# A change to a kernel

A Trainium2 kernel in raw Bass. Each change is traced through the code before it is run; then its result is given, and at the end why.

## The inputs

From the reference program:

~~~python
kernel_name = 'mk_flamingo_gated_d1_seqx_r8_c08eb0'
~~~

The reference program's inputs, by name, type and shape:

~~~text
x: float32 [64, 64, 128]
ctx_512: float32 [64, 64, 64]
g_xattn: float32 [1]
g_ffn: float32 [1]
L0_xattn_Wq: float32 [128, 128]
L0_xattn_bq: float32 [128]
L0_xattn_Wk: float32 [64, 128]
L0_xattn_bk: float32 [128]
L0_xattn_Wv: float32 [64, 128]
L0_xattn_bv: float32 [128]
L0_ffn_Wr: float32 [128, 8]
L0_ffn_br: float32 [8]
L0_ffn_W1: float32 [8, 128, 512]
L0_ffn_W2: float32 [8, 512, 128]
~~~

## The kernel

This version passes the check below. Parts that the changes do not touch are left out, as marked.

~~~python
from contextlib import ExitStack
import concourse.bass as bass
from concourse import mybir
P = 128
F32 = mybir.dt.float32
BF16 = mybir.dt.bfloat16
I32 = mybir.dt.int32
ALU = mybir.AluOpType
ACT = mybir.ActivationFunctionType
AX = mybir.AxisListType
LN_EPS = 1e-5
GT = 4
# ... lines 13 to 18 left out
SHIFT, RSTD, SCALE, TOKEN, ROW = 128, 129, 130, 131, 132
def after(eng, s, g, each=1):
    if g >= 0:
        eng.wait_ge(s, (g + 1) * each)
def attention_moe(nc, x, ctx_in, g_xattn, g_ffn, Wq, bq, Wk, bk, Wv, bv, Wr, br, W1, W2, out):
    B, S, D = x.shape
    KD = ctx_in.shape[2]
    KA = KD + 1
    E, _, F = W1.shape
# ... lines 28 to 30 left out
    XW = E + D
    VW = XW + 1
    N = B * S
    TILES = N // P
    NG = TILES // GT
    FC = F // P
    H = P // 2
    FULL = (N - E * (P - 1)) // P + 1
    HALVES = (N - FULL * P + E * (H - 1)) // H
    PAIRS = HALVES - HALVES // 2
# ... lines 41 to 51 stand in the diff
    BATCH_AT = {first: i for i, (_, first, _) in enumerate(BATCHES)}
# ... lines 53 to 61 stand in the diff
    assert (FULL, HALVES) == (25, 21) and PAIRS == PAIRED + 1
    assert D == P and S == 64 and KD == 64 and GT * P == 512 and NG == 8 and F == 512
    assert (E - 1) * REGION // P + 1 < 256
# ... lines 65 to 69 left out
    with ExitStack() as stack:
# ... lines 71 to 74 left out
        def bank(name, n=1):
            return stack.enter_context(nc.psum_tensor(name, [P, n, 512], F32))
        x_all = sb("x_all", [P, TILES, XW])
# ... lines 78 to 82 left out
        wvg_sb = sb("wvg_sb", [KA, VW])
# ... lines 84 to 90 left out
        before = sb("before", [P, P], BF16)
# ... lines 92 to 103 left out
        rows = sb("rows", [P, TILES, E + ROW])
# ... lines 105 to 110 left out
        ctxT = [sb(f"ctxT_{i}", [KA, GT // 2, 2, 2, S]) for i in range(3)]
# ... lines 112 to 114 left out
        probsT = [sb(f"probsT_{i}", [P, GT // 2, P]) for i in range(2)]
        values = [sb(f"values_{i}", [P, GT, VW]) for i in range(2)]
        inv_sum = sb("inv_sum", [P, 2, GT // 2, 1])
# ... lines 118 to 135 left out
        weights_at = sb("weights_at", [1, FULL + HALVES], I32)
        tile_at = sb("tile_at", [1, FULL + HALVES], I32)
        counts = sb("counts", [1, E])
        count_up = [sb(f"count_up_{s}", [1, E], I32) for s in range(len(STAGES))]
# ... lines 140 to 143 left out
        taken = [sb(f"taken_{s}", [1, E + 1]) for s in range(len(STAGES))]
# ... lines 145 to 165 left out
        tok = [sb(f"tok_{j}", [P, ROW]) for j in range(FFN_TILES)]
        tokn = [sb(f"tokn_{i}", [P, D]) for i in range(2)]
        toknT = [sb(f"toknT_{i}", [P, P]) for i in range(DEEP)]
        w1_now = [sb(f"w1_now_{i}", [P, F]) for i in range(DEEP)]
# ... lines 170 to 187 stand in the diff
        wvgT_ps, wvgr_ps = banks_o[:, 1, 0:KA], banks_o[0:KA, 1, P:P + E]
        repeats_ps = bank_s[:, 0:STAGE_TILES[LAST_STAGE][1] - STAGE_TILES[LAST_STAGE][0]]
        tT_ps = bank_x[:, 0:P]
        h_ps = [bank_q, banks_v[:, 0, :], banks_v[:, 1, :], bank_p]
        y_ps = [banks_o[:, 0, 0:D], banks_o[:, 1, 0:D]]
# ... lines 193 to 214 left out
        xnT_done, ctxT_done, qT_done, scores_done, probsT_done, v_done, attn_done, routeT_done, prefix_done = (
            sem("xnT_done"), sem("ctxT_done"), sem("qT_done"), sem("scores_done"), sem("probsT_done"),
            sem("v_done"), sem("attn_done"), sem("routeT_done"), sem("prefix_done"))
        max_done, x_routed, sums_done, x2_ready, bn2, aggregated2, ln2_stats = (
            sem("max_done"), sem("x_routed"), sem("sums_done"), sem("x2_ready"),
            sem("bn2"), sem("aggregated2"), sem("ln2_stats"))
        rstd2_ready = sem("rstd2_ready")
        scaled_done, logits_ready, routing, onehot_ready, summed, place_done, placed = (
            sem("scaled_done"), sem("logits_ready"), sem("routing"), sem("onehot_ready"), sem("summed"),
            sem("place_done"), sem("placed"))
        ROUTING = 5
        scattered = [sem(f"scattered{s}") for s in range(len(STAGES))]
        pads_ready, guards_written = sem("pads_ready"), sem("guards_written")
        counts_done, counts_copied, table_step, table_ready = (
            sem("counts_done"), sem("counts_copied"), sem("table_step"), sem("table_ready"))
        starts_ready, repeats_ready, repeats_done, skip_ready = (
            sem("starts_ready"), sem("repeats_ready"), sem("repeats_done"), sem("skip_ready"))
        tok_in = [sem(f"tok_in{j}") for j in range(FFN_TILES)]
# ... lines 233 to 238 left out
        def live(g):
            return 0 <= g < NG
        def parts(j):
            return P if j < FULL + PAIRED else H
        def loads(j):
            return 32 if FULL <= j < FULL + PAIRED else 16
        def x_of(g, t):
            return x_all[:, g * GT + t, E:XW]
        def group(g):
            return slice(g * GT, (g + 1) * GT)
# ... lines 249 to 255 stand in the diff
            return (3, 3) if g == 0 else (2, 2) if g < 2 else (0, GT) if g < 4 else (0, 2) if g < NG - 1 else (0, 0)
        def normed(g, engine):
# ... lines 258 to 260 left out
        def _(sp):
            def load_x(g):
                sp.dma_start(x_all[:, group(g), E:XW], x_tok[:, group(g), :]).then_inc(x_in[g], 16)
# ... lines 264 to 266 left out
            sp.dma_start(x_all[:, 0:half, E:XW], x_tok[:, 0:half, :]).then_inc(x_in[0], 16)
            sp.dma_start(x_all[:, half:GT, E:XW], x_tok[:, half:GT, :]).then_inc(x_in0_rest, 16)
# ... lines 269 to 288 left out
            def load_tiles(first, n):
                for u, r in enumerate(at_regs[0:n]):
                    at = sp.snap(r, min_val=0, max_val=E * REGION - P)
                    sp.dma_start(tok[first + u][:], scratch[bass.ds(at, P), :]).then_inc(tok_in[first + u], 16)
            for s in range(LAST_STAGE):
                sp.wait_ge(table_ready, s + 1)
                for stage, first, n in BATCHES:
# ... lines 296 to 302 left out
            def load_half(p, h, r):
                at = sp.snap(r, min_val=0, max_val=E * REGION - H)
                sp.dma_start(tok[FULL + p][h * H:h * H + H, :], scratch[bass.ds(at, H), :]).then_inc(tok_in[FULL + p], 16)
            def load_w2_second(p, r):
                at = sp.snap(r, min_val=0, max_val=(E - 1) * F)
# ... lines 308 to 312 left out
            for first, n in PAIR_BATCHES:
                seconds = min(n, PAIRED - first)
                at = FULL + PAIRS + first
# ... lines 316 to 323 left out
            sp.wait_ge(tok_out, 16 * FFN_TILES)
        @block.gpsimd
        def _(pool):
# ... lines 327 to 359 left out
            def normalise_one(g, t):
                pool.wait_ge(rstd1_ready, g + 1)
                after(pool, xnT_done, g - NORMED)
                at = g * GT + t
# ... lines 364 to 369 left out
            nc.gpsimd.iota(rows[:, :, E + TOKEN:E + ROW].bitcast(I32), [[P, TILES]], base=0, channel_multiplier=1
# ... lines 371 to 386 left out
            for s in range(1, len(STAGES)):
# ... lines 388 to 400 left out
            def scatter_rows(g, t):
                nc.gpsimd.indirect_dma_start(
                    out=scratch, out_offset=bass.IndirectOffsetOnAxis(ap=row_at[:, g * GT + t:g * GT + t + 1], axis=0),
                    in_=rows[:, g * GT + t, E:E + ROW], in_offset=None
# ... lines 405 to 410 left out
            def scatter_tile(j):
                pool.wait_ge(y_added, j + 1)
                n = parts(j)
                at = tok[j][:, TOKEN:ROW].bitcast(I32) if j < FULL else token_at[0:n, j - FULL:j - FULL + 1]
                nc.gpsimd.indirect_dma_start(
                    out=out_tok, out_offset=bass.IndirectOffsetOnAxis(ap=at, axis=0),
                    in_=tok[j][0:n, 0:D], in_offset=None, bounds_check=N - 1, oob_is_err=False).then_inc(tok_out, 16)
# ... lines 418 to 426 stand in the diff
                scatter_rows(g, t)
                if at in RSTD2_AT:
# ... lines 429 to 435 stand in the diff
            act.dma_start(wk_sb[0:KD, :], Wk).then_inc(fold_w_in, 16)
            act.dma_start(wk_sb[KD:KA, :], bk.rearrange("(a d) -> a d", a=1)).then_inc(fold_w_in, 16)
# ... lines 438 to 443 left out
            def experts_of(i):
                stage, first, n = BATCHES[i]
# ... lines 446 to 449 left out
            def copy_w1(j):
                after(act, h_done, j - DEEP)
                nc.scalar.copy(w1_now[j % DEEP][:], w1_sb[:, bass.ds(w_at[j], F)]).then_inc(w1_copied, 1)
            def normalise(g):
                act.wait_ge(rstd1_ready, g + 1)
                after(act, xnT_done, g - NORMED)
                for t in range(norm_split(g)[1], GT):
                    at = g * GT + t
                    nc.scalar.activation(xn[g % NORMED][:, t, :], x_of(g, t), ACT.Identity, scale=mv1[:, at, 2:3]
                                         ).then_inc(xn_ready_act, 1)
            def copy_xnT(g):
                act.wait_ge(xnT_done, g + 1)
                after(act, qT_done, g - 2)
                nc.scalar.copy(xnT[g % 2][:], bank_x).then_inc(xnT_copied, 1)
            def copy_ctxT(g):
                act.wait_ge(ctxT_done, g + 1)
                after(act, scores_done, g - 3)
                after(act, v_done, g - 3)
# ... lines 468 to 470 left out
            def copy_qT(g):
                act.wait_ge(qT_done, g + 1)
                after(act, scores_done, g - 2)
                after(act, routeT_done, g - 2)
                nc.scalar.activation(qT[g % 2][:], bank_q[0:QR, :], ACT.Identity, bias=bqk_sb[:, 0:1]
                                     ).then_inc(qT_copied, 1)
            def copy_v(g):
                act.wait_ge(v_done, g + 1)
                after(act, attn_done, g - 2)
                nc.scalar.copy(values[g % 2][:].rearrange("p (b t) c -> p b t c", b=2), v_ps).then_inc(v_copied, 1)
            def copy_probsT(g):
                act.wait_ge(probsT_done, g + 1)
                after(act, attn_done, g - 2)
                nc.scalar.copy(probsT[g % 2][:], pT_ps).then_inc(probsT_copied, 1)
            def exp_scores(g):
                after(act, probsT_done, g - 2)
# ... lines 487 to 491 left out
            def tanh_logits(g):
                act.wait_ge(logits_ready, g + 1)
                after(act, onehot_ready, g - 2)
                nc.scalar.activation(tanh_half[g % 2][:], logits[g % 2][:], ACT.Tanh, scale=0.5).then_inc(tanh_ready, 1)
            def normalise_tile(j):
                if j > 0 and j in BATCH_AT:
                    experts_of(BATCH_AT[j])
                if j < FFN_TILES:
                    n = parts(j)
                    act.wait_ge(tok_in[j], loads(j))
                    after(act, toknT_done, j - 2)
                    nc.scalar.activation(tokn[j % 2][0:n, :], tok[j][0:n, 0:D], ACT.Identity, bias=tok[j][0:n, SHIFT:RSTD],
                                         scale=tok[j][0:n, RSTD:SCALE]).then_inc(tokn_ready, 1)
            def gelu(j):
                act.wait_ge(h_done, j + 1)
                after(act, y_done, j - DEEP)
# ... lines 508 to 522 left out
            copy_qT(0)
            copy_ctxT(1)
            normalise(1)
            for k in range(NG):
# ... lines 527 to 532 left out
                else:
                    if live(k + 2):
# ... lines 535 to 546 stand in the diff
                if k == 1:
                    tanh_logits(0)
                if live(k + 3):
# ... lines 550 to 553 left out
            copy_w1(0)
            normalise_tile(0)
# ... lines 556 to 561 stand in the diff
                    copy_w1(2)
# ... lines 563 to 571 stand in the diff
            def stats1_of(g, first=0, end=GT):
                dve.wait_ge(x_in[g], 16)
                for t in range(g * GT + first, g * GT + end):
                    last = nc.vector.bn_stats(stats1[:, t, :], x_all[:, t, E:XW])
# ... lines 576 to 590 left out
            def normalise(g):
                dve.wait_ge(rstd1_ready, g + 1)
                for t in range(0, norm_split(g)[0]):
                    at = g * GT + t
                    nc.vector.tensor_scalar(xn[g % NORMED][:, t, :], x_of(g, t), mv1[:, at, 2:3], None, ALU.mult
                                            ).then_inc(xn_ready_dve, 1)
            def std1(g):
                var, rstd, std = (mv1[:, group(g), c:c + 1] for c in (1, 2, 3))
                dve.wait_ge(rstd1_ready, g + 1)
                nc.vector.tensor_tensor(std, var, rstd, ALU.mult).then_inc(std1_ready, 1)
# ... lines 601 to 612 left out
            def scale_weights():
                dve.wait_ge(value_w_in, 32)
                dve.wait_ge(gates_ready, 1)
                nc.vector.tensor_scalar(wvg_sb[:, E:XW], wv_sb[:], tanh_gates[0:KA, 0:1], None, ALU.mult
                                        ).then_inc(wvg_scaled, 1)
                nc.vector.tensor_scalar(half_gate[:], tanh_gates[:, 1:2], 0.5, None, ALU.mult)
                nc.vector.memset(wvg_sb[0:KD, XW:VW], 0.0)
                nc.vector.memset(wvg_sb[KD:KA, XW:VW], 1.0).then_inc(wvg_ones, 1)
# ... lines 621 to 626 left out
            def row_maxima(g):
                dve.wait_ge(scores_done, g + 1)
                after(dve, probs_ready, g - 2)
                nc.vector.tensor_reduce(minus_max[g % 2][:], s_ps, AX.X, ALU.max, negate=True).then_inc(max_done, 1)
            wide = [P, GT, E]
            def route_x(g):
                dve.wait_ge(routeT_done, g + 1)
                dve.wait_ge(std1_ready, g + 1)
                nc.vector.tensor_tensor(x_all[:, group(g), 0:E], l1_ps[:, :, 0:E], mv1[:, group(g), 3:4].broadcast_to(wide),
                                        ALU.mult).then_inc(x_routed, 1)
            def place_of_group(g):
                dve.wait_ge(prefix_done, g + 1)
                nc.vector.tensor_tensor(place_of[:], prefix_ps(g), onehot[g % 2][:], ALU.mult).then_inc(place_done, 1)
            def place_rows(g):
                dve.wait_ge(place_done, g + 1)
                with nc.allow_low_precision(reason="whole numbers below 2**24 are exact"):
                    nc.vector.tensor_reduce(row_at[:, group(g)], place_of[:], AX.X, ALU.add).then_inc(placed, 1)
            def scale_logits(g):
                dve.wait_ge(rstd2_ready, g + 1)
                nc.vector.tensor_tensor(scaled[:], rows[:, group(g), 0:E], column(g, RSTD).broadcast_to(wide), ALU.mult
                                        ).then_inc(scaled_done, 1)
                nc.vector.scalar_tensor_tensor(out=column(g, SHIFT), in0=column(g, SHIFT), scalar=-1.0,
                                               in1=column(g, RSTD), op0=ALU.mult, op1=ALU.mult)
            def bias_logits(g):
                dve.wait_ge(scaled_done, g + 1)
                after(dve, tanh_ready, g - 2)
                nc.vector.tensor_tensor(logits[g % 2][:], scaled[:], br_sb[:].unsqueeze(1).broadcast_to(wide), ALU.add
# ... lines 654 to 664 stand in the diff
                dve.wait_ge(sums_done, g + 1)
            def residual_last(g):
                residual(g, GT - 1).then_inc(x2_ready, 1)
                dve.wait_ge(x2_ready, g + 1)
            def bn_stats2(g, t):
                return nc.vector.bn_stats(stats2[:, t, :], rows[:, g * GT + t, E:XW])
            def bn_aggr2(g, t):
                return nc.vector.bn_aggr(rows[:, g * GT + t, E + SHIFT:E + SCALE], stats2[:, t, :])
            def choose(c, step):
                if not live(c):
# ... lines 675 to 691 left out
                if step == 4:
                    after(dve, prefix_done, c - 2)
# ... lines 694 to 698 left out
                if step == 6:
                    after(dve, prefix_done, c - 1)
                    nc.vector.tensor_tensor(so_far[(c + 1) % 2][:], so_far[c % 2][:], group_sum[:], ALU.add
                                            ).then_inc(summed, 1)
            def stats2_of(s, t):
                if live(s):
                    last = bn_stats2(s, t)
                    if t == GT - 1:
                        last.then_inc(bn2, 1)
            def aggregate2(s, t):
                if live(s):
                    dve.wait_ge(bn2, s + 1)
                    last = bn_aggr2(s, t)
                    if t == GT - 1:
                        last.then_inc(aggregated2, 1)
            def variance2(s):
                if live(s):
                    dve.wait_ge(aggregated2, s + 1)
                    nc.vector.tensor_scalar(column(s, RSTD), column(s, RSTD), LN_EPS, None, ALU.add
                                            ).then_inc(ln2_stats, 1)
# ... lines 719 to 745 left out
            def copy_counts(s):
                dve.wait_ge(counts_done, s + 1)
                dve.wait_ge(prefix_done, STAGES[s][0])
                if s == COUNT_STAGE:
                    nc.vector.tensor_copy(counts[:], cnt_ps[s][0:1, :])
                    nc.vector.tensor_scalar(count_up[LAST_STAGE][:], cnt_ps[s][0:1, :], float(H - 1), None, ALU.add)
                nc.vector.tensor_copy(count_up[s][:], cnt_ps[s][0:1, :]).then_inc(counts_copied, 1)
            def count_tiles(s):
                dve.wait_ge(table_consts, 1)
                dve.wait_ge(counts_copied, min(s, COUNT_STAGE) + 1)
                link(nc.vector.tensor_scalar(n_tiles[:], count_up[s][:], 6 if s == LAST_STAGE else 7, None,
                                             ALU.logical_shift_right))
            def count_left(s):
                linked()
                nc.vector.tensor_tensor(taken_step[:], taken[s][:, 1:E + 1], taken[s][:, 0:E], ALU.subtract)
                link(nc.vector.scalar_tensor_tensor(out=left[:], in0=taken[s][:, 0:E],
                                                    scalar=-2.0 if s == LAST_STAGE else -1.0, in1=n_tiles[:],
                                                    op0=ALU.mult, op1=ALU.add))
            def sum_tiles(s):
                linked()
                nc.vector.tensor_scalar(region_step[:], taken_step[:], float(P), float(REGION), ALU.mult, ALU.add)
                link(nc.vector.tensor_tensor_scan(end_tile[:, 1:E + 1], ones_e[:], left[:], 0.0, ALU.mult, ALU.add))
            def pass_experts(s):
# ... lines 769 to 779 left out
            def move_rows(s):
                tiles = STAGE_TILES[s][1] - STAGE_TILES[s][0]
                deep = [1, tiles, E]
                linked()
                nc.vector.tensor_reduce(expert[:, 0:tiles], passed[:, 0:tiles, :], AX.X, ALU.add)
                link(nc.vector.tensor_tensor(moved[:, 0:tiles, :], passed[:, 0:tiles, :],
                                             row_step[:].unsqueeze(1).broadcast_to(deep), ALU.mult))
            def place_tiles(s):
# ... lines 788 to 799 left out
            def cap_ends(s):
                linked()
                link(nc.vector.tensor_scalar(end_capped[:], end_tile[:], float(STAGE_TILES[s][1] - STAGE_TILES[s][0]),
                                             None, ALU.min))
            def take_now(s):
                linked()
                link(nc.vector.tensor_tensor(taken_now[:], end_capped[:, 1:E + 1], end_capped[:, 0:E], ALU.subtract))
            def take_tiles(s):
                linked()
                link(nc.vector.tensor_tensor(taken[s + 1][:, 0:E], taken[s][:, 0:E], taken_now[:], ALU.add))
# ... lines 810 to 854 left out
            def experts_of_seconds(first):
                n, at = SECOND_AT[first], FULL + PAIRS + first
# ... lines 857 to 865 left out
            def copy_transposed(j):
                if j < FFN_TILES:
                    n = parts(j)
                    dve.wait_ge(toknT_done, j + 1)
                    after(dve, h_done, j - DEEP)
                    nc.vector.tensor_copy(toknT[j % DEEP][:, 0:n], tT_ps[:, 0:n]).then_inc(toknT_copied, 1)
# ... lines 872 to 895 left out
            for k in range(NG):
                if k < 4:
                    std1(k)
                if k == 1:
                    sums(0)
                    sums_ready(0)
                    residual(0, 0)
                    residual(0, 1)
                    route_x(1)
                    row_maxima(1)
                    residual(0, 2)
                    residual_last(0)
# ... lines 908 to 910 left out
                    scale_logits(0)
                    variance1(6)
                    bias_logits(0)
                    continue
                if k == 2:
                    sums(1)
                    choose(0, 0)
                    row_maxima(2)
                    choose(0, 1)
                    route_x(2)
                    choose(0, 2)
                    sums_ready(1)
                    residual(1, 0)
                    choose(0, 3)
                    residual(1, 1)
                    choose(0, 4)
                    residual(1, 2)
                    choose(0, 5)
                    place_of_group(0)
                    residual_last(1)
                    place_rows(0)
                    choose(0, 6)
                    for t in range(GT):
                        stats2_of(1, t)
                    for t in range(GT):
                        aggregate2(1, t)
                    variance2(1)
                    stats1_of(7, 0, 2)
                    continue
                if k == 0:
                    row_maxima(0)
                    fold_value_weights()
                    route_x(0)
# ... lines 944 to 948 left out
                    aggregate1(4)
                    variance1(4)
# ... lines 951 to 1135 stand in the diff
                if j == 14:
                    place_tiles(5)
                    shift_last_tiles()
                    halve_row_numbers()
                copy_w1_second(j + 3 - FULL)
                mask_repeats(j + 1)
                if j + 4 - FULL in SECOND_AT:
                    experts_of_seconds(j + 4 - FULL)
        @block.tensor
        def _(pe):
            def keep_busy(n, at):
                for _ in range(n):
                    nc.tensor.matmul(at, filler[:, 0:P], filler[:], start=True, stop=True)
# ... lines 1149 to 1156 left out
            def transpose_xn(g):
                if g > 0:
                    after(pe, ctxT_copied, min(g, NG - 1))
                for t in range(GT):
                    xn_of(g, t)
                    last = nc.tensor.transpose(bank_x[:, t * P:(t + 1) * P], xn[g % NORMED][:, t, :], ident[:])
                last.then_inc(xnT_done, 1)
            def transpose_ctx(g):
                pe.wait_ge(ctx_in_sem[g], 16)
                pe.wait_ge(ctx_ones, 1 if g < 2 else 2)
                after(pe, xnT_copied, g - 1)
# ... lines 1168 to 1170 left out
            def project(g):
# ... lines 1172 to 1174 left out
                after(pe, qT_copied, g - 1)
                after(pe, x_routed, g - 1)
                nc.tensor.matmul(bank_q[0:QR, :], wqk_sb[:], xnT[g % 2][:], start=True, stop=True).then_inc(qT_done, 1)
            def scores(g):
                pe.wait_ge(qT_copied, g + 1)
                pe.wait_ge(ctxT_copied, g + 1)
                after(pe, probs_ready, g - 1)
                for t in range(GT):
                    for b in range(2):
                        cols = slice(t * P + b * S, t * P + b * S + S)
                        last = nc.tensor.matmul(s_ps[b * S:b * S + S, t, :], qT[g % 2][0:KA, cols],
# ... lines 1186 to 1188 left out
            def project_values(g):
                pe.wait_ge(ctxT_copied, g + 1)
                after(pe, v_copied, g - 1)
# ... lines 1192 to 1194 left out
                                                wvg_sb[:], start=True, stop=True)
                last.then_inc(v_done, 1)
# ... lines 1197 to 1203 stand in the diff
                last.then_inc(probsT_done, 1)
# ... lines 1205 to 1217 stand in the diff
                pe.wait_ge(qT_copied, g + 1)
                for t in range(GT):
                    last = nc.tensor.transpose(l1_ps[:, t, :], qT[g % 2][WR_AT:QR, t * P:(t + 1) * P],
                                               ident[WR_AT:QR, WR_AT:QR])
                last.then_inc(routeT_done, 1)
            def count_groups(s, g=NG):
                groups = STAGES[s][0]
                pe.wait_ge(summed, groups)
                after(pe, x2_ready, g - 1)
                nc.tensor.matmul(cnt_ps[s], ones_b[:], so_far[groups % 2][:], start=True, stop=True
                                 ).then_inc(counts_done, 1)
            def prefix(g):
                pe.wait_ge(onehot_ready, g + 1)
                after(pe, summed, g - 1)
# ... lines 1232 to 1242 left out
            def experts_of(i):
                stage, first, n = BATCHES[i]
# ... lines 1245 to 1248 left out
            def transpose_tile(j):
                if j < FFN_TILES:
                    pe.wait_ge(tokn_ready, j + 1)
                    after(pe, toknT_copied, j - 1)
                    if j < FULL:
# ... lines 1254 to 1259 left out
            def up_pair(j):
                p = j - FULL
# ... lines 1262 to 1283 left out
            def up(j):
                if j < FFN_TILES:
                    pe.wait_ge(toknT_copied, j + 1)
                    pe.wait_ge(w1_copied, j + 1)
                    after(pe, gelu_done, j - DEEP)
                    if j >= FULL:
# ... lines 1290 to 1296 left out
            def down(j):
                pe.wait_ge(gelu_done, j + 1)
                after(pe, y_added, j - 2)
                if j >= FULL:
# ... lines 1301 to 1307 left out
            keep_busy(8, bank_s)
# ... lines 1309 to 1314 left out
            keep_busy(2, bank_s)
# ... lines 1316 to 1325 left out
            project(0)
            transpose_ctx(1)
            pe.wait_ge(wvg_scaled, 1)
# ... lines 1329 to 1335 stand in the diff
                    pe.wait_ge(wvgT_copied, 1)
                    nc.tensor.matmul(wvgr_ps, wvgT_sb[:], wqk_sb[:, WR_AT:WR_END], start=True, stop=True
# ... lines 1338 to 1341 left out
                    project_values(0)
                    transpose_probs(0)
                    transpose_ctx(2)
# ... lines 1345 to 1373 stand in the diff
            keep_busy(2, bank_x)
            transpose_tile(0)
            transpose_tile(1)
# ... lines 1377 to 1385 stand in the diff
                down(j)
                if j == STAGE_TILES[LAST_STAGE][0] - 4:
                    pe.wait_ge(repeats_ready, 1)
                    pe.wait_ge(placed, NG)
                    pe.wait_ge(counts_copied, COUNT_STAGE + 1)
# ... lines 1391 to 1406 stand in the diff
    import numpy as _np
    import concourse.bacc as _bacc
# ... lines 1409 to 1421 left out
~~~

## The check

Each version is built for the chip and then run in the instruction-level simulator with its race detector on. The run must end, and the outputs must be finite and agree with the reference within bounds. A version can fail by a data race, a semaphore race, a deadlock, NaN or inf, wrong values, a read of memory that it has not written, or a refusal by the build. The simulator fills memory that was never written with NaN and refuses most reads of bytes that still belong to an earlier tile.

## Change 1, to the kernel above

~~~diff
--- before.py
+++ after.py
@@ -41,11 +41,11 @@
     PAIRED = HALVES // 2
     FFN_TILES = FULL + PAIRS
     REGION = N + P
-    STAGES = [(NG - 5, 5), (NG - 4, 9), (NG - 3, 13), (NG - 1, 21), (NG, FULL), (NG, FULL + HALVES)]
+    STAGES = [(NG - 5, 5), (NG - 4, 9), (NG - 3, 13), (NG - 2, 17), (NG, FULL), (NG, FULL + HALVES)]
     STAGE_TILES = [(0 if s == 0 else STAGES[s - 1][1], t) for s, (_, t) in enumerate(STAGES)]
     STAGE_OF_GROUP = [min(s for s, (groups, _) in enumerate(STAGES) if g < groups) for g in range(NG)]
     STAGE_AT = {groups: s for s, (groups, _) in enumerate(STAGES)}
-    BATCHES = [(0, 0, 5), (1, 5, 4), (2, 9, 4), (3, 13, 4), (3, 17, 4),
+    BATCHES = [(0, 0, 5), (1, 5, 4), (2, 9, 4), (3, 13, 4), (4, 17, 4),
                (4, 21, 4), (5, 25, 4), (5, 29, 4), (5, 33, 3)]
     PAIR_BATCHES = [(0, 4), (4, 4), (8, 3)]
     SECOND_AT = {0: 4, 4: 3, 7: 3}
@@ -53,9 +53,8 @@
     BATCH_MIDDLE = {first + n // 2: i for i, (_, first, n) in enumerate(BATCHES)}
     LAST_STAGE = len(STAGES) - 1
     COUNT_STAGE = LAST_STAGE - 1
-    RSTD2_AT = {0: 1, 3: 2, 5: 3, 8: 4, 11: 5, 17: 6, 23: 7}
+    RSTD2_AT = {0: 1, 3: 2, 5: 3, 11: 4, 15: 5, 17: 6, 21: 7}
     RSTD1_AT = 3
-    EARLY_RESULTS = 4
     MOST = max(t1 - t0 for t0, t1 in STAGE_TILES)
     assert all(groups * GT * P - E * (P - 1) > (t - 1) * P for groups, t in STAGES[:-1])
     assert sum(n for _, _, n in BATCHES) == FFN_TILES and max(n for _, _, n in BATCHES) <= RING
@@ -170,18 +169,20 @@
         hT = [sb(f"hT_{i}", [P, F]) for i in range(DEEP)]
         w1_second = [sb(f"w1_second_{i}", [P, F]) for i in range(SECONDS)]
         w2_second = [sb(f"w2_second_{p}", [P, FC * D]) for p in range(PAIRED)]
-        bank_x, bank_q, bank_s, bank_p = (bank("bank_x")[:, 0, :], bank("bank_q")[:, 0, :],
-                                          bank("bank_s")[:, 0, :], bank("bank_p")[:, 0, :])
+        bank_x, bank_q = bank("bank_x")[:, 0, :], bank("bank_q")[:, 0, :]
+        banks_sp = bank("banks_sp", 2)
+        bank_s, bank_p = banks_sp[:, 0, :], banks_sp[:, 1, :]
         banks_v, banks_o = bank("banks_v", 2), bank("banks_o", 2)
         s_ps = bank_s[:, 0:GT * S].rearrange("p (t k) -> p t k", t=GT)
         pT_ps = bank_p[:, 0:GT * S].rearrange("k (p q) -> k p q", q=P)
         l1_ps = bank_q[:, 0:P].rearrange("p (t r) -> p t r", t=GT)
         v_ps = banks_v[:, :, 0:2 * VW].rearrange("p b (t c) -> p b t c", c=VW)
         o_ps = banks_o[:, :, 0:2 * VW].rearrange("p b (t c) -> p b t c", c=VW)
-        pf_ps = [b[:, GT * S:GT * (S + E)].rearrange("p (t e) -> p t e", t=GT) for b in (bank_p, bank_s)]
+        last_o_ps = banks_sp[:, :, 0:2 * VW].rearrange("p b (t c) -> p b t c", c=VW)
+        pf_ps = [b[:, 2 * VW:2 * VW + GT * E].rearrange("p (t e) -> p t e", t=GT) for b in (bank_p, bank_s)]
         cnt_ps = [b[:, c:c + E] for b, c in ((banks_o[:, 0, :], 2 * VW), (banks_o[:, 0, :], 2 * VW + E),
-                                             (banks_o[:, 0, :], 2 * VW + 2 * E),
-                                             (bank_s, GT * (S + E)), (bank_s, GT * (S + E) + E))]
+                                             (bank_s, 2 * VW + GT * E), (bank_s, 2 * VW + GT * E + E),
+                                             (bank_s, 2 * VW + GT * E + 2 * E))]
         wT_ps, wkT_ps = bank_p[:, 0:D], bank_p[:, D:D + KA + 1]
         gates_ps = banks_v[:, 1, 0:2]
         wqk_ps, bqk_ps, wr_ps = banks_v[:, 0, 0:KA], banks_v[0:KA, 0, KA:KA + 1], banks_o[:, 0, 0:E]
@@ -249,7 +250,9 @@
         def column(g, c):
             return rows[:, group(g), E + c:E + c + 1]
         def prefix_ps(g):
-            return pf_ps[0 if g < NG - 3 else 1]
+            return pf_ps[0 if g < NG - 4 else 1]
+        def attended(g):
+            return o_ps if g < NG - 1 else last_o_ps
         def ctx_bank(g):
             return bank_q if g == 0 else bank_x
         def norm_split(g):
@@ -418,9 +421,6 @@
             pool.wait_ge(ids_ready, 1)
             for at in range(NG * GT):
                 g, t = divmod(at, GT)
-                if at == (NG - 1) * GT:
-                    for j in range(EARLY_RESULTS):
-                        scatter_tile(j)
                 if t == 0:
                     pool.wait_ge(rstd2_ready, g + 1)
                     pool.wait_ge(placed, g + 1)
@@ -429,7 +429,7 @@
                     rstd2(RSTD2_AT[at])
                 if at == RSTD1_AT:
                     rstd1(NG - 1)
-            for j in range(EARLY_RESULTS, FFN_TILES):
+            for j in range(FFN_TILES):
                 scatter_tile(j)
         @block.scalar
         def _(act):
@@ -535,12 +535,12 @@
                         copy_ctxT(k + 2)
                     if 2 < k < NG - 2:
                         tanh_logits(k - 2)
+                    if k == NG - 2:
+                        copy_qT(k + 1)
                     copy_v(k)
-                    if k >= NG - 2:
-                        tanh_logits(k - 2)
                 if k > 0:
                     copy_probsT(k)
-                if live(k + 1):
+                if live(k + 1) and k != NG - 2:
                     copy_qT(k + 1)
                 if live(k + 2):
                     copy_xnT(k + 2)
@@ -556,6 +556,7 @@
             normalise_tile(1)
             copy_w1(1)
             normalise_tile(2)
+            tanh_logits(NG - 4)
             for j in range(FFN_TILES):
                 gelu(j)
                 if j == 0:
@@ -563,9 +564,11 @@
                 normalise_tile(j + 3)
                 if j + 3 < FFN_TILES:
                     copy_w1(j + 3)
-                if j == 1:
+                if j == 2:
+                    tanh_logits(NG - 3)
+                if j == 5:
                     tanh_logits(NG - 2)
-                if j == 6:
+                if j == 7:
                     tanh_logits(NG - 1)
         @block.vector
         def _(dve):
@@ -654,11 +657,11 @@
                                         ).then_inc(logits_ready, 1)
             def sums(g):
                 dve.wait_ge(attn_done, g + 1)
-                nc.vector.reciprocal(inv_sum[:], o_ps[:, :, :, XW:VW]).then_inc(sums_done, 1)
+                nc.vector.reciprocal(inv_sum[:], attended(g)[:, :, :, XW:VW]).then_inc(sums_done, 1)
             def residual(g, t):
                 at = g * GT + t
                 return nc.vector.scalar_tensor_tensor(
-                    out=rows[:, at, 0:XW], in0=o_ps[:, t % 2, t // 2, 0:XW], scalar=inv_sum[:, t % 2, t // 2, :],
+                    out=rows[:, at, 0:XW], in0=attended(g)[:, t % 2, t // 2, 0:XW], scalar=inv_sum[:, t % 2, t // 2, :],
                     in1=x_all[:, at, :], op0=ALU.mult, op1=ALU.add)
             def sums_ready(g):
                 dve.wait_ge(x_routed, g + 1)
@@ -951,185 +954,222 @@
                     aggregate1(5)
                     variance1(5)
                     continue
-                c, last = k - 2, k == NG - 1
+                if k == NG - 2:
+                    sums(k - 1)
+                    choose(3, 5)
+                    route_x(k)
+                    sums_ready(k - 1)
+                    residual(k - 1, 0)
+                    choose(3, 6)
+                    row_maxima(k)
+                    copy_counts(0)
+                    residual(k - 1, 1)
+                    count_tiles(0)
+                    place_of_group(3)
+                    residual(k - 1, 2)
+                    count_left(0)
+                    place_rows(3)
+                    sum_tiles(0)
+                    residual_last(k - 1)
+                    std1(k + 1)
+                    pass_experts(0)
+                    stats2_of(k - 1, 0)
+                    move_rows(0)
+                    stats2_of(k - 1, 1)
+                    place_tiles(0)
+                    stats2_of(k - 1, 2)
+                    cap_ends(0)
+                    continue
+                if k == NG - 1:
+                    row_maxima(k)
+                    take_now(0)
+                    stats2_of(k - 2, 3)
+                    take_tiles(0)
+                    aggregate2(k - 2, 0)
+                    aggregate2(k - 2, 1)
+                    aggregate2(k - 2, 2)
+                    aggregate2(k - 2, 3)
+                    sums(k - 1)
+                    variance2(k - 2)
+                    dve.wait_ge(sums_done, k)
+                    residual(k - 1, 0)
+                    residual(k - 1, 1)
+                    scale_logits(4)
+                    route_x(k)
+                    residual(k - 1, 2)
+                    bias_logits(4)
+                    residual_last(k - 1)
+                    copy_counts(1)
+                    stats2_of(k - 1, 0)
+                    count_tiles(1)
+                    stats2_of(k - 1, 1)
+                    count_left(1)
+                    stats2_of(k - 1, 2)
+                    sum_tiles(1)
+                    stats2_of(k - 1, 3)
+                    continue
+                c = k - 2
                 sums(k - 1)
                 if k > 3:
                     choose(c - 1, 5)
                 route_x(k)
                 sums_ready(k - 1)
-                if k == 3 or last:
+                if k == 3:
                     row_maxima(k)
-                if last:
-                    place_tiles(0)
-                    place_of_group(k - 3)
                 residual(k - 1, 0)
                 if k > 3:
                     choose(c - 1, 6)
-                if k == NG - 2:
-                    copy_counts(0)
-                if last:
-                    scale_logits(c)
                 residual(k - 1, 1)
-                if k > 3 and not last:
+                if k > 3:
                     row_maxima(k)
-                if k == NG - 2:
-                    count_tiles(0)
-                if last:
-                    bias_logits(c)
-                if k > 3 and not last:
                     place_of_group(k - 3)
                 residual(k - 1, 2)
-                if k == NG - 2:
-                    count_left(0)
                 if k > 3:
                     place_rows(k - 3)
-                if not last:
-                    scale_logits(c)
-                if k == NG - 2:
-                    sum_tiles(0)
-                if last:
-                    copy_counts(1)
+                scale_logits(c)
                 residual_last(k - 1)
-                if last:
-                    cap_ends(0)
-                else:
-                    bias_logits(c)
-                if live(k + 1):
-                    std1(k + 1)
+                bias_logits(c)
+                std1(k + 1)
                 if k == 3:
                     stats1_of(7, 2, GT)
-                if k == NG - 2:
-                    pass_experts(0)
                 stats2_of(k - 1, 0)
-                if last:
-                    take_now(0)
                 stats2_of(k - 1, 1)
-                if k == NG - 2:
-                    move_rows(0)
-                if last:
-                    take_tiles(0)
                 stats2_of(k - 1, 2)
                 choose(c, 0)
                 stats2_of(k - 1, 3)
                 choose(c, 1)
                 aggregate2(k - 1, 0)
                 aggregate2(k - 1, 1)
-                if not last:
-                    aggregate2(k - 1, 2)
+                aggregate2(k - 1, 2)
                 choose(c, 2)
-                if last:
-                    count_tiles(1)
-                    aggregate2(k - 1, 2)
                 aggregate2(k - 1, 3)
-                if last:
-                    count_left(1)
                 choose(c, 3)
-                if last:
-                    sum_tiles(1)
-                    copy_transposed(0)
-                    sums(NG - 1)
                 variance2(k - 1)
                 choose(c, 4)
                 if k == 3:
                     aggregate1(7)
                     variance1(7)
+            sums(NG - 1)
+            pass_experts(1)
             sums_ready(NG - 1)
+            copy_transposed(0)
             residual(NG - 1, 0)
-            choose(NG - 3, 5)
+            move_rows(1)
+            copy_transposed(1)
             residual(NG - 1, 1)
-            copy_transposed(1)
-            choose(NG - 3, 6)
+            place_tiles(1)
             residual(NG - 1, 2)
-            pass_experts(1)
-            copy_counts(2)
+            copy_transposed(2)
             residual_last(NG - 1)
-            move_rows(1)
-            copy_transposed(2)
-            place_tiles(1)
-            place_of_group(NG - 3)
-            scale_logits(NG - 2)
-            place_rows(NG - 3)
-            bias_logits(NG - 2)
-            stats2_of(NG - 1, 0)
             cap_ends(1)
+            choose(4, 0)
+            take_now(1)
+            choose(4, 1)
+            take_tiles(1)
             for j in range(FFN_TILES):
                 residual2(j)
                 copy_transposed(j + 3)
                 if j == 0:
-                    stats2_of(NG - 1, 1)
-                    take_now(1)
-                    stats2_of(NG - 1, 2)
-                    take_tiles(1)
-                    stats2_of(NG - 1, 3)
+                    choose(4, 2)
+                    aggregate2(6, 0)
+                    aggregate2(6, 1)
+                    choose(4, 3)
+                    aggregate2(6, 2)
+                    aggregate2(6, 3)
+                    choose(4, 4)
+                    variance2(6)
+                    choose(4, 5)
+                    scale_logits(5)
+                    choose(4, 6)
+                    bias_logits(5)
+                if j == 1:
+                    stats2_of(7, 0)
+                    stats2_of(7, 1)
+                    stats2_of(7, 2)
+                    stats2_of(7, 3)
+                if j == 2:
+                    place_of_group(4)
+                    aggregate2(7, 0)
+                    aggregate2(7, 1)
+                    place_rows(4)
+                    aggregate2(7, 2)
+                    aggregate2(7, 3)
+                    choose(5, 0)
+                    variance2(7)
+                    choose(5, 1)
+                if j == 3:
+                    copy_counts(2)
+                    choose(5, 2)
                     count_tiles(2)
-                if j == 1:
-                    choose(NG - 2, 0)
-                    aggregate2(NG - 1, 0)
-                    aggregate2(NG - 1, 1)
-                    choose(NG - 2, 1)
+                    choose(5, 3)
                     count_left(2)
-                    aggregate2(NG - 1, 2)
-                    choose(NG - 2, 2)
+                    choose(5, 4)
                     sum_tiles(2)
-                    aggregate2(NG - 1, 3)
-                    choose(NG - 2, 3)
+                    choose(5, 5)
+                if j == 4:
                     pass_experts(2)
-                if j == 2:
-                    choose(NG - 2, 4)
-                    variance2(NG - 1)
+                    choose(5, 6)
                     move_rows(2)
-                    choose(NG - 2, 5)
                     place_tiles(2)
-                    choose(NG - 2, 6)
-                if j == 3:
+                if j == 5:
                     cap_ends(2)
+                    place_of_group(5)
                     take_now(2)
+                    scale_logits(6)
+                    place_rows(5)
                     take_tiles(2)
-                if j == 4:
-                    place_of_group(NG - 2)
-                    place_rows(NG - 2)
+                    bias_logits(6)
+                if j == 6:
                     copy_counts(3)
+                    choose(6, 0)
                     count_tiles(3)
-                if j == 5:
+                    choose(6, 1)
                     count_left(3)
+                    choose(6, 2)
                     sum_tiles(3)
-                    scale_logits(NG - 1)
+                    choose(6, 3)
                     pass_experts(3)
-                    bias_logits(NG - 1)
-                if j == 6:
+                    choose(6, 4)
+                if j == 7:
+                    scale_logits(7)
+                    choose(6, 5)
                     move_rows(3)
+                    bias_logits(7)
+                    choose(6, 6)
                     place_tiles(3)
-                if j == 7:
-                    choose(NG - 1, 0)
+                if j == 8:
                     cap_ends(3)
-                    choose(NG - 1, 1)
+                    place_of_group(6)
                     take_now(3)
-                    choose(NG - 1, 2)
+                    choose(7, 0)
+                    place_rows(6)
                     take_tiles(3)
-                    choose(NG - 1, 3)
-                if j == 8:
-                    choose(NG - 1, 4)
-                    choose(NG - 1, 5)
-                    choose(NG - 1, 6)
+                    choose(7, 1)
+                    choose(7, 2)
+                    choose(7, 3)
+                    choose(7, 4)
+                if j == 9:
+                    choose(7, 5)
+                    choose(7, 6)
                 if j == 10:
-                    place_of_group(NG - 1)
-                    place_rows(NG - 1)
+                    place_of_group(7)
+                    place_rows(7)
+                if j == 11:
                     copy_counts(4)
-                if j == 11:
                     count_tiles(4)
                     count_left(4)
                     sum_tiles(4)
                     pass_experts(4)
-                if j == 12:
                     move_rows(4)
                     place_tiles(4)
+                if j == 12:
                     cap_ends(4)
                     take_now(4)
                     take_tiles(4)
                     count_tiles(5)
-                if j == 13:
                     count_left(5)
                     sum_tiles(5)
+                if j == 13:
                     pass_experts(5)
                     move_rows(5)
                     find_last_rows()
@@ -1197,7 +1237,7 @@
             def transpose_probs(g):
                 pe.wait_ge(probs_ready, g + 1)
                 after(pe, probsT_copied, g - 1)
-                after(pe, place_done, 0 if g == 2 else g - 3)
+                after(pe, place_done, 0 if g == 2 else min(g - 3, 2))
                 for p in range(GT // 2):
                     last = nc.tensor.transpose(pT_ps[:, p, :], probs[g % 2][:, 2 * p:2 * p + 2, :].rearrange("q t k -> q (t k)"),
                                                ident[:])
@@ -1205,13 +1245,14 @@
             def attend(g):
                 pe.wait_ge(probsT_copied, g + 1)
                 pe.wait_ge(v_copied, g + 1)
-                after(pe, x2_ready, g - 1)
-                if g - 3 in STAGE_AT and g > 5:
-                    pe.wait_ge(counts_copied, STAGE_AT[g - 3] + 1)
+                if g < NG - 1:
+                    after(pe, x2_ready, g - 1)
+                if g == NG - 2:
+                    pe.wait_ge(counts_copied, 1)
                 for p in range(GT // 2):
                     for t, b in ((0, 0), (1, 1), (0, 1), (1, 0)):
                         keys, queries = slice(t * S, t * S + S), slice(b * S, b * S + S)
-                        last = nc.tensor.matmul(o_ps[queries, t, p, :], probsT[g % 2][keys, p, queries],
+                        last = nc.tensor.matmul(attended(g)[queries, t, p, :], probsT[g % 2][keys, p, queries],
                                                 values[g % 2][keys, 2 * p + b, :], start=True, stop=True)
                 last.then_inc(attn_done, 1)
             def transpose_route(g):
@@ -1329,7 +1370,7 @@
             nc.tensor.transpose(wvgT_ps, wvg_sb[:, E:XW], ident[0:KA, 0:KA]).then_inc(wvgT_done, 1)
             keep_busy(2, bank_s)
             pe.wait_ge(consts_ready, 1)
-            for k in range(NG):
+            for k in range(NG - 2):
                 scores(k)
                 if k == 0:
                     transpose_route(0)
@@ -1345,29 +1386,35 @@
                 else:
                     if k > 3:
                         prefix(k - 3)
-                    if live(k + 2):
-                        transpose_ctx(k + 2)
+                    transpose_ctx(k + 2)
                     project_values(k)
                 if k == 2:
                     prefix(0)
-                if live(k + 1):
-                    project(k + 1)
-                if k == NG - 1:
-                    keep_busy(3, bank_x)
+                project(k + 1)
                 if k > 0:
                     transpose_probs(k)
                 else:
                     attend(0)
-                if live(k + 2):
-                    transpose_xn(k + 2)
-                if k == NG - 1:
-                    keep_busy(4, bank_x)
+                transpose_xn(k + 2)
                 if k - 2 in STAGE_AT and k > 4:
                     count_groups(STAGE_AT[k - 2], k)
                 if k > 0:
                     attend(k)
-                if live(k + 1):
-                    transpose_route(k + 1)
+                transpose_route(k + 1)
+            before_last, last_group = NG - 2, NG - 1
+            scores(before_last)
+            project(last_group)
+            prefix(before_last - 3)
+            project_values(before_last)
+            transpose_probs(before_last)
+            scores(last_group)
+            project_values(last_group)
+            count_groups(1, before_last)
+            attend(before_last)
+            transpose_route(last_group)
+            transpose_probs(last_group)
+            keep_busy(2, bank_x)
+            attend(last_group)
             experts_of(0)
             pe.wait_ge(expert_w_in, 16 * 2)
             pe.wait_ge(place_done, NG - 4)
@@ -1377,9 +1424,8 @@
             up(0)
             transpose_tile(2)
             up(1)
-            prefix(NG - 3)
-            pe.wait_ge(x2_ready, NG)
-            pe.wait_ge(counts_copied, 3)
+            pe.wait_ge(x2_ready, NG - 1)
+            pe.wait_ge(counts_copied, 2)
             for j in range(FFN_TILES):
                 if j in BATCH_MIDDLE and BATCH_MIDDLE[j] + 1 < len(BATCHES):
                     experts_of(BATCH_MIDDLE[j] + 1)
@@ -1391,16 +1437,28 @@
                     nc.tensor.matmul(repeats_ps, ones_row[:], repeats[:, 0:STAGE_TILES[LAST_STAGE][1] - STAGE_TILES[LAST_STAGE][0]],
                                      start=True, stop=True).then_inc(repeats_done, 1)
                 transpose_tile(j + 3)
+                if j == 1:
+                    pe.wait_ge(x2_ready, NG)
                 up(j + 2)
-                if j == 3:
-                    pe.wait_ge(placed, NG - 2)
-                    count_groups(COUNT_STAGE - 1)
-                    prefix(NG - 2)
+                if j == 1:
+                    prefix(4)
+                if j == 2:
+                    count_groups(2)
+                if j == 4:
+                    pe.wait_ge(placed, 5)
+                    pe.wait_ge(counts_copied, 3)
+                    prefix(5)
+                if j == 5:
+                    count_groups(3)
+                if j == 7:
+                    pe.wait_ge(placed, 6)
+                    pe.wait_ge(counts_copied, 4)
+                    prefix(6)
                 if j == 9:
-                    pe.wait_ge(placed, NG - 1)
-                    pe.wait_ge(counts_copied, COUNT_STAGE)
-                    count_groups(COUNT_STAGE)
-                    prefix(NG - 1)
+                    pe.wait_ge(placed, 7)
+                    prefix(7)
+                if j == 10:
+                    count_groups(4)
 _INS = ["x", "ctx_512", "g_xattn", "g_ffn", "L0_xattn_Wq", "L0_xattn_bq", "L0_xattn_Wk", "L0_xattn_bk",
         "L0_xattn_Wv", "L0_xattn_bv", "L0_ffn_Wr", "L0_ffn_br", "L0_ffn_W1", "L0_ffn_W2"]
 def kernel(**inputs):
~~~

### Trace

1. Hunks in order.
   - STAGES[3] becomes (6, 17); tiles 17 to 20 move to stage 4. RSTD2_AT is redrawn and EARLY_RESULTS goes.
   - `banks_sp` joins bank_s and bank_p. `last_o_ps` lies on both; `pf_ps` moves to columns 274:306. cnt_ps 0 and 1 sit in banks_o, and 2, 3, 4 in bank_s.
   - `prefix_ps` uses bank_p for g < 4, else bank_s. `attended(7)` is `last_o_ps`.
   - Pool: early result scatters are removed.
   - ACT: copy_qT(7) goes before copy_v(6); the tanh calls for groups 4 to 7 move.
   - DVE: `sums` and `residual` read `attended`; the schedule for k = 6, 7 and j = 0 to 13 is rewritten.
   - PE: the place_done wait in `transpose_probs` is capped, `attend` waits are changed, k = 6 and 7 are unrolled, and prefixes and counts are spread over j = 1 to 10.

2. Do shapes and assertions hold? FULL = 25 gives (4096 - 127E)//128 = 24, so E = 8, XW = 136 and VW = 137. Stage 3 gives 6*512 - 1016 = 2056 > 2048, and stage 4 gives 3080 > 3072. Batches sum to 36 = 25 + 11. The highest count column is 330, below 512. PSUM banks are 1 + 1 + 2 + 2 + 2 = 8. These close.

3. Does the pool chain deadlock? rstd2(4) at at=11 follows placed >= 3, from place_rows(2) at k=5, and variance2(4) at k=5; scale_logits(4) at k=7 can run. rstd2(5) at at=15 needs placed >= 4 (k=6) and variance2(5) (k=7), both before scale_logits(5) at j=0. rstd2(6) at at=17 needs placed >= 5 (j=2) and feeds scale_logits(6) at j=5. rstd2(7) at at=21 needs placed >= 6 (j=5) and feeds scale_logits(7) at j=7. No cycle shows.

4. Are tables in time? Tile 5 is first copied at j=2, and place_tiles(1) stands before the loop. Tile 9 is copied at j=6; place_tiles(2) is at j=4. Tile 13 is copied at j=10; place_tiles(3) is at j=7. Tile 17 is copied at j=14; place_tiles(4) is at j=11 and group 7 is placed at j=10. The SP waits beyond table_ready are left out. The printed order closes.

5. ACT against PE at k = 6, 7. PE runs scores(6), project(7), prefix(3), project_values(6), transpose_probs(6), scores(7). scores(7) needs qT_copied >= 8, given by copy_qT(7), which now precedes copy_v(6). project_values(7) needs v_copied >= 7; copy_v(6) needs v_done >= 7 and attn_done >= 5, both earlier. No cycle.

6. Is so_far overwritten under a count? choose(c,6) writes so_far[(c+1)%2] after prefix_done >= c. count_groups(1) reads so_far[0]; choose(5,6) overwrites it after prefix(4), which PE issues later. count_groups(2) reads so_far[1]; choose(6,6) waits for prefix(5) at j=4, after the count at j=2. count_groups(3) at j=5 precedes prefix(6) at j=7. Since matmuls complete in order, this closes.

7. Is `last_o_ps` free for attend(7)? `probsT_copied, g + 1` means >= 8, so ACT has read bank_p; exp_scores(7) preceded that and has read bank_s. place_of_group(3) precedes residual_last(5), whose x2_ready = 6 attend(6) awaited. Later, PE waits x2_ready >= 8 before prefix(4) writes bank_s. Closed.

8. Who guards bank_p after prefix(3)? `prefix_ps(3)` is bank_p. DVE's place_of_group(3) waits prefix_done >= 4, then reads bank_p columns 274:306. PE follows the prefix with project_values(6) and transpose_probs(6), writing bank_p columns 0:256. Its guard is `after(pe, place_done, 0 if g == 2 else min(g - 3, 2))`. For g = 4 it waits place_done >= 2, after prefix(1). For g = 5 it waits >= 3, after prefix(2). For g = 6, min(3, 2) = 2 gives >= 3, which place_of_group(2) already met at k=5. The old expression gave >= 4.

9. Does another wait supply the missing edge? transpose_probs(6) waits probs_ready >= 7, and row_maxima(6) feeds that. In the DVE order row_maxima(6) comes first, then copy_counts(0), residual(5,1), count_tiles(0), and only then place_of_group(3). probsT_copied >= 6 concerns group 5. project_values(6) waits on ctxT_copied and v_copied >= 6; neither follows place_of_group(3). No printed wait puts the read before the transposes. The columns are disjoint, but the Trainium skill's PSUM page says two engines in one bank and quadrant at once collide whatever the address, and that guards must go by bank. This is an unordered PE write against a DVE read on all four quadrants.

10. Are bank_s counts guarded against prefix reads? At PE j=1 prefix(4) writes bank_s. At j=2 count_groups(2) writes bank_s columns 306:314 after summed >= 5 (choose(4,6), DVE j=0) and x2_ready >= 8. DVE reads prefix_ps(4) in place_of_group(4) in its j=2 block, after copy_transposed(5). PE's j=2 waits include y_added >= 1 in down(2), toknT_copied >= 5 for transpose_tile(5), and toknT_copied >= 5 in up(4). None covers that read; `pe.wait_ge(placed, 5)` comes only at j=4. So this pair is open too.

11. The same shape recurs. prefix(5) is at j=4 and count_groups(3) at j=5 with summed >= 6 from choose(5,6) at DVE j=4, while place_of_group(5) is in DVE's j=5 block. prefix(7) at j=9 and count_groups(4) at j=10 face place_of_group(7) in DVE's j=10 block. In the other direction copy_counts waits `prefix_done, STAGES[s][0]`, and prefix(5) and prefix(6) wait counts_copied 3 and 4, so those pairs close.

12. Weighing. No deadlock, shape fault or stale data shows in printed lines. The first fault met is transpose_probs(6) writing bank_p against place_of_group(3) reading it; the bank_s counts at j = 2, 5 and 10 follow. Values would stay right where accesses do not overlap in time, so a bank conflict report is the expected first failure. What remains uncertain is whether the detector reports an unordered pair with disjoint columns on a schedule where the accesses miss each other. The forecast is a data race of the PSUM bank kind.

Verdict before the run: it fails with a data race (chance of passing: 12 in 100).

### Result

The version failed with a data race.

~~~text
PsumBankConflict: PSUM bank conflict (core 0): PE WRITE(banks_sp) and the earlier DVE READ(banks_sp) both use PSUM bank 3, partitions 0-31, and nothing orders them: the earlier instruction is DVE instruction #236 and engine PE is only synchronized with DVE instructions through #232.
Prior Instruction I-2022 : DVE TensorTensor wait:S[prefix_done]>=4 out=[dt.float32@place_of_set:[[32, 128], [1, 32]]] in=[dt.float32@banks_sp_set+786:[[1024, 128], [1, 32]], dt.bfloat16@onehot_1_set:[[32, 128], [1, 32]]] op=AluOpType.mult  update:S[place_done]++1
Current Instruction I-3148 :  PE Matmult wait:S[place_done]>=3 out=[dt.float32@banks_sp_set+512:[[1024, 128], [1, 128]]] in=[dt.float32@ident_set:[[128, 128], [1, 128]], dt.float32@probs_0_set:[[256, 128], [1, 128]]] start_tensor_calc=True stop_tensor_calc=True is_transpose=True tile_size=(128, 128) tile_position=(0, 0) 
~~~

## Trying a fix

Step 8 found this fault. I-3148 is `transpose_probs(6)`, whose capped guard gives `place_done>=3`; I-2022, with `prefix_done>=4`, is `place_of_group(3)`, DVE #236, past #232. Four places are needed before the transpose. Steps 10 and 11 name three count writes also lacking a guard.

~~~diff
--- before.py
+++ after.py
@@ -1238,5 +1238,5 @@
                 pe.wait_ge(probs_ready, g + 1)
                 after(pe, probsT_copied, g - 1)
-                after(pe, place_done, 0 if g == 2 else min(g - 3, 2))
+                after(pe, place_done, 0 if g == 2 else min(g - 3, 3))
                 for p in range(GT // 2):
                     last = nc.tensor.transpose(pT_ps[:, p, :], probs[g % 2][:, 2 * p:2 * p + 2, :].rearrange("q t k -> q (t k)"),
@@ -1444,4 +1444,5 @@
                     prefix(4)
                 if j == 2:
+                    pe.wait_ge(place_done, 5)
                     count_groups(2)
                 if j == 4:
@@ -1450,4 +1451,5 @@
                     prefix(5)
                 if j == 5:
+                    pe.wait_ge(place_done, 6)
                     count_groups(3)
                 if j == 7:
@@ -1459,4 +1461,5 @@
                     prefix(7)
                 if j == 10:
+                    pe.wait_ge(place_done, 8)
                     count_groups(4)
 _INS = ["x", "ctx_512", "g_xattn", "g_ffn", "L0_xattn_Wq", "L0_xattn_bq", "L0_xattn_Wk", "L0_xattn_bk",
~~~

Groups 6 and 7 now wait for `place_done>=4`, which needs only `prefix(3)`, issued earlier. The cap still keeps group 7 from awaiting `place_of_group(4)`, which would deadlock. At j = 2, 5 and 10, DVE needs transposes and prefixes that PE issues before the new waits, so no cycle shows. The remaining risk is a further ordering fault in the rewritten schedule or in left-out table code; passing is likelier than not. Chance of passing: 79 in 100.

The patched version passed the check.

The run confirms that the patched guard closes the reported pair and that the new waits bring no deadlock; the patched version was not run on a chip. The patch cures the fault. The three count waits close a pair each by the code, but no run tested them alone.

The "needs only `prefix(3)`" written before the patched run is too narrow. `sums(k - 1)`, `route_x(k)`, `row_maxima(k)` and `copy_counts(0)` stand before that read, so it also needs `attend(5)`, `transpose_route(6)`, `scores(6)` and `count_groups(0)`, which PE issues earlier too. Given up is the freedom of group 6's transposes to precede `place_of_group(3)`, and of the three counts to precede the reads that they now await.

## Why change 1 failed

The rule is the Trainium skill's PSUM page: two engines may not use one bank and quadrant at once, whatever the columns. It measures error 1004 and wrong reads for such a pair, so a chip is harmed when the two accesses overlap; this kernel was not run on one. Before the change, `g - 3` made the transposes of each group from 3 on wait for the read of `prefix(g - 3)`; the cap left group 6 waiting only for the read of `prefix(2)`.

The trace in hindsight. The forecast was right. Step 8 decided it, and step 9 showed that no other wait stands in. The result settles step 12's doubt: the checker does report an unordered pair on disjoint columns.

The second fault, in steps 10 and 11, was reported by no run. The patched version closes it by `place_done` waits of 5, 6 and 8 before `count_groups(2)`, `(3)` and `(4)`. Each read that they await stands in the DVE block of the same j, likely after `residual2(j)` has waited for the down matmul of that j, which PE issues before the wait. The body of `residual2` is left out, as are the SP waits in step 4 and `exp_scores` in step 7.

To carry over. When a change alters a wait that guards a PSUM bank, or moves buffers between banks, compute the waited value for each group and compare it with the other engines' earlier reads and writes of that bank in the same quadrants. Between two engines, all columns of one bank and quadrant count as the same memory.
